# A change to a kernel

A Trainium2 kernel in raw Bass for eight cores. Each change is traced through the code before it is run; then its result is given, and at the end why.

## The inputs

From the reference program:

~~~python
kernel_name = 'mk_prb_d1_jaxref_4096_321ca8'
def setup_inputs(seed: int = 0):
    np.random.seed(seed)
    _w = jnp.asarray
    def _L0_attn_setup():
        import jax, jax.numpy as jnp
        import numpy as np
        H = 4096
        NH = 32
        QR = 1536
        KVR = 512
        RD = 64
        ND = 128
        VD = 128
        QK = RD + ND
        EPS = 1e-06
        THETA = 10000.0
        B, S = (2, 1024)
        def rmsnorm(x, w):
            norm = jnp.sqrt(jnp.sum(x * x, axis=-1, keepdims=True)) * x.shape[-1] ** (-0.5)
            return x / (norm + EPS) * w
        def rope_cos_sin(seq_len):
            inv_freq = 1.0 / THETA ** (jnp.arange(0, RD, 2, dtype=jnp.float32) / RD)
            t = jnp.arange(seq_len, dtype=jnp.float32)
            freqs = jnp.outer(t, inv_freq)
            emb = jnp.concatenate([freqs, freqs], -1)
            return (jnp.cos(emb), jnpp_cos_sin_dummy() if False else jnp.sin(emb))
        def rotate_half(x):
            x1, x2 = jnp.split(x, 2, axis=-1)
            return jnp.concatenate([-x2, x1], axis=-1)
        key = jax.random.key(seed)
        ks = jax.random.split(key, 8)
        sc = 0.02
        return {'hidden_states': jax.random.normal(ks[0], (B, S, H), jnp.float32), 'w_qa': jax.random.normal(ks[1], (H, QR), jnp.float32) * sc, 'g_qa': jnp.ones((QR,), jnp.float32), 'w_qb': jax.random.normal(ks[2], (QR, NH * QK), jnp.float32) * sc, 'w_kva': jax.random.normal(ks[3], (H, KVR + RD), jnp.float32) * sc, 'g_kva': jnp.ones((KVR,), jnp.float32), 'w_kvb': jax.random.normal(ks[4], (KVR, NH * (ND + VD)), jnp.float32) * sc, 'w_o': jax.random.normal(ks[5], (NH * VD, H), jnp.float32) * sc}
    _L0_attn_in = _L0_attn_setup()
    def _L0_ffn_setup():
        import jax, jax.numpy as jnp
        import numpy as np
        OUT, IN, RANK = (4096, 4096, 1024)
        B, T = (4, 4096)
        key = jax.random.key(seed)
        kx, ku, ks, kv = jax.random.split(key, 4)
        x = jax.random.normal(kx, (B, T, IN), dtype=jnp.float32)
        U = jax.random.normal(ku, (OUT, RANK), dtype=jnp.float32) / np.sqrt(OUT)
        S = jax.random.uniform(ks, (RANK,), dtype=jnp.float32, minval=0.1, maxval=10.0)
        S = jnp.sort(S)[::-1]
        V = jax.random.normal(kv, (IN, RANK), dtype=jnp.float32) / np.sqrt(IN)
        return {'x': x, 'U': U, 'S': S, 'V': V}
    _L0_ffn_in = _L0_ffn_setup()
    _d = {
        "L0_attn_hidden_states": _L0_attn_in["hidden_states"],
        "L0_attn_w_qa": _L0_attn_in["w_qa"],
        "L0_attn_g_qa": _L0_attn_in["g_qa"],
        "L0_attn_w_qb": _L0_attn_in["w_qb"],
        "L0_attn_w_kva": _L0_attn_in["w_kva"],
        "L0_attn_g_kva": _L0_attn_in["g_kva"],
        "L0_attn_w_kvb": _L0_attn_in["w_kvb"],
        "L0_attn_w_o": _L0_attn_in["w_o"],
        "L0_ffn_U": _L0_ffn_in["U"],
        "L0_ffn_S": _L0_ffn_in["S"],
        "L0_ffn_V": _L0_ffn_in["V"],
    }
    _x0 = _d["L0_attn_hidden_states"]
    _d["L0_attn_hidden_states"] = jax.random.normal(jax.random.fold_in(jax.random.key(seed), 1), (2, 4096, 4096), dtype=_x0.dtype)
    del _x0
    return _d
~~~

## The kernel

This version passes the check below. Parts that the changes do not touch are left out, as marked.

~~~python
import math
import numpy as np
from contextlib import ExitStack
import concourse.bass as bass
import concourse.mybir as mybir
from concourse.bass_utils import run_bass_kernel_spmd
F32 = mybir.dt.float32
BF16 = mybir.dt.bfloat16
AF = mybir.ActivationFunctionType
ALU = mybir.AluOpType
AX = mybir.AxisListType
D, QR, KVR, NH, RANK = 4096, 1536, 512, 32, 1024
TO, TB = 1024, 4096
RD, ND, VD = 64, 128, 128
DC, QRC, KVC, RC = D // 128, QR // 128, KVR // 128, RANK // 128
TSB, TSO, NQC, KS, NJ = TB // 128, TO // 128, TO // 512, TB // 128, D // 512
KVW, HW, KW = KVR + RD, ND + RD, ND + VD
EPS_LN, EPS_RMS = 1e-5, 1e-6
SCALE = (ND + RD) ** (-0.5)
NW = QRC + RC
NB, BT = TB // 256, 256
NSLOT = 5
KVH = 290
KVP = 2 * KVH
T0 = TSB - TSO
def build_program():
    nc = bass.Bass("TRN2", target_bir_lowering=False)
    def din(name, shape):
        return nc.dram_tensor(name, list(shape), F32, kind="ExternalInput").ap()
    xb = din("xb", (NB, 128, DC * BT))
    x = din("x", (TO, D))
    wcols = din("wcols", (NW, 128, DC * 128))
    g_qa = din("g_qa", (QR,))
    w_qb = din("w_qb", (QR, NH * HW))
    w_kva = din("w_kva", (128, DC * KVW))
    g_kva = din("g_kva", (KVR,))
    w_kvb = din("w_kvb", (KVR, NH * KW))
    w_o = din("w_o", (NJ, 128, NH * 512))
# ... lines 39 to 46 left out
    out = nc.dram_tensor("out", [TO, D], F32, kind="ExternalOutput").ap()
    oT_st = nc.dram_tensor("oT_st", [NH, 128, TO], BF16, kind="Internal").ap()
    with ExitStack() as top:
        E = top.enter_context
        def sem(name):
            return E(nc.semaphore(name))
        def at(name, shape, dt, kb):
            return nc.alloc_sbuf_tensor_at(name, shape, dt, offset=16512 + int(kb * 1024))
# ... lines 55 to 58 left out
        ones_f32 = at("ones_f32", [128, 128], F32, 1.25)
# ... lines 60 to 67 left out
        NCONST = len(const_vals) + 5
# ... lines 69 to 77 left out
        dgr = at("dgr", [128, 128], F32, 35.03125)
        junk = at("junk", [128, 512], BF16, 35.53125)
        qsq = [at("qsq0", [128, 512], BF16, 36.53125), at("qsq1", [128, 512], BF16, 37.53125)]
        w_kva_bf = at("w_kva_bf", [128, DC * KVP], BF16, 46.53125)
        u = at("u", [128, KVP], F32, 82.8125)
        kvn_bf = [at(f"kvn_bf{j}", [128, KVR + 128], BF16, 85.125 + 1.25 * j) for j in range(2)]
        stat = at("stat", [128, 32], F32, 87.625)
        ropa = at("ropa", [128, RD], F32, 87.75)
        ropb = at("ropb", [128, RD], F32, 88)
        kd_a = at("kd_a", [128, 128], BF16, 88.25)
        X = at("X", [128, NSLOT * DC * BT], BF16, 90.53125)
        tab = at("tab", [128, NB * 256], BF16, 170.53125)
        wcol = [at(f"wcol{i}", [128, DC * 128], BF16, (178.53125, 186.53125, 154.53125, 162.53125)[i])
                for i in range(4)]
        mrB = at("mrB", [128, 2 * TO], F32, 194.53125)
        g_kvaB = at("g_kvaB", [128, KVR], F32, 202.53125)
        cwB = at("cwB", [128, KVP], F32, 204.53125)
        knopeT = [at("knopeT0", [128, TB], BF16, 154.53125), at("knopeT1", [128, TB], BF16, 90.53125)]
        V1h = [at("V1h0", [128, TB], BF16, 162.53125), at("V1h1", [128, TB], BF16, 98.53125)]
        PT = [at(f"PT{i}", [128, 1024], BF16, 106.53125 + 2 * i) for i in range(4)]
        qnopeT = [at(f"qnopeT{i}", [128, TO], BF16, 114.53125 + 2 * i) for i in range(2)]
        qropeM = [at(f"qropeM{i}", [128, TO], BF16, 118.53125 + 2 * i) for i in range(2)]
        qr = at("qr", [128, TO], BF16, 122.53125)
        qcos = at("qcos", [128, TO], BF16, 124.53125)
        qsin = at("qsin", [128, TO], BF16, 126.53125)
        qrot = at("qrot", [128, TO], BF16, 128.53125)
        sq = [at(f"sq{i}", [128, 1024], BF16, 130.53125 + 2 * i) for i in range(2)]
# ... lines 105 to 123 left out
        s_ps = [E(nc.psum_tensor(f"sps{i}", [128, 1024], F32)) for i in range(2)]
        av_ps = [E(nc.psum_tensor(f"avps{i}", [128, 512], F32)) for i in range(2)]
        f_ps = [E(nc.psum_tensor(f"fps{i}", [128, 512], F32)) for i in range(2)]
        kv_ps, gr_ps, kcn_ps, krp_ps, qu_ps = s_ps, f_ps, av_ps[0], av_ps[1], f_ps
        ssq_ps = s_ps[0]
        out_ps = [s_ps[k // 2][:, (k % 2) * 512:(k % 2) * 512 + 512] for k in range(4)]
        v_const, d_const, d_c32 = sem("v_const"), sem("d_const"), sem("d_c32")
        d_wk = [sem(f"d_wk{i}") for i in range(4)]
        d_x0 = [sem(f"d_x0_{i}") for i in range(4)]
        d_x = [sem(f"d_x{i}") for i in range(NSLOT)]
        t_kv, t_cw, v_cw = sem("t_kv"), sem("t_cw"), sem("v_cw")
        v_ssx, v_nm, v_nv, s_sd, v_r, v_u = (sem(n) for n in ("v_ssx", "v_nm", "v_nv", "s_sd", "v_r", "v_u"))
        v_ssu, s_t1, v_d, v_rd, v_s, v_kvn = (sem(n) for n in ("v_ssu", "s_t1", "v_d", "v_rd", "v_s", "v_kvn"))
        v_krs, v_ro, v_kro, v_dg = sem("v_krs"), sem("v_ro"), sem("v_kro"), sem("v_dg")
        t_kcn, t_krp, s_kct, s_krp, v_cen = sem("t_kcn"), sem("t_krp"), sem("s_kct"), sem("s_krp"), sem("v_cen")
        v_km, v_kda, t_kr2, v_kr2 = sem("v_km"), sem("v_kda"), sem("t_kr2"), sem("v_kr2")
        d_wcol = [sem(f"d_wcol{i}") for i in range(4)]
        d_cq = sem("d_cq")
        t_q, s_sq, v_raw, t_ssq = sem("t_q"), sem("s_sq"), sem("v_raw"), sem("t_ssq")
        s_rt, v_ra, v_re, v_ri, v_rB = sem("s_rt"), sem("v_ra"), sem("v_re"), sem("v_ri"), sem("v_rB")
        t_h, v_h = sem("t_h"), sem("v_h")
        d_wqn = [sem(f"d_wqn{i}") for i in range(2)]
        d_wqr = [sem(f"d_wqr{i}") for i in range(2)]
        d_wkv = [sem(f"d_wkv{i}") for i in range(2)]
        t_k, s_k, s_ksq, t_ks = sem("t_k"), sem("s_k"), sem("s_ksq"), sem("t_ks")
# ... lines 149 to 166 left out
        NST = 32
        def adds_done(g):
            return 15 * (g // 16) + max(g % 16, 1)
        def pairs(t):
            return t // 2 + 1
        QUNITS = [(0, 0), (1, 0), (2, 0), (0, 1), (1, 1), (2, 1)]
        QUNITS += [(c, hf) for c in range(3, QRC) for hf in range(NQC)]
        NQU = len(QUNITS)
        def chunk_done(e, i):
            if i < QRC:
                e.wait_ge(t_q, QUNITS.index((i, 1)) + 1)
            else:
                e.wait_ge(t_h, 2 * (i - QRC) + 2)
        def xslot(b):
            return (3 + b) % NSLOT
        def block_landed(e, b):
            e.wait_ge(d_x[xslot(b)], 32 * math.ceil(b / NSLOT))
        Xv = X[:].rearrange("p (s c n) -> p s c n", s=NSLOT, c=DC)
        def heads_stored(e, n):
            e.wait_ge(d_os[0], 16 * (n // 2))
            e.wait_ge(d_os[1], 16 * (n // 2))
        def store(e, n):
            j, tc, pb = n // TSO, n % TSO, n % 2
            e.wait_ge(v_out, n + 1)
            e.dma_start(out=out[tc * 128:(tc + 1) * 128, j * 512:(j + 1) * 512], in_=stage[pb][:]
                        ).then_inc(d_out[pb], 16)
        def sync_program(e):
            e.dma_start(out=ident_f32[:], in_=ident[:, :]).then_inc(d_c32, 16)
            e.dma_start(out=g_kvaB[:], in_=g_kva[None, :].broadcast_to((128, KVR))).then_inc(d_c32, 16)
            e.dma_start(out=g_qaT[:], in_=g_qa.rearrange("(c p) -> p c", p=128),
                        allow_slow_non_contiguous=True).then_inc(d_c32, 16)
            e.dma_start(out=SvT[:], in_=Sv.rearrange("(c p) -> p c", p=128),
                        allow_slow_non_contiguous=True).then_inc(d_c32, 16)
            for h in range(-1, NH):
                t = h + 1
# ... lines 202 to 246 left out
        def gpsimd_program(e):
            wk_dst = w_kva_bf[:].rearrange("p (c m) -> p c m", c=DC)
            for k in range(4):
# ... lines 250 to 253 left out
                e.dma_start(out=Xv[:, xslot(0), c, :],
                            in_=xb[0, :, 8 * k * BT:(8 * k + 8) * BT].rearrange("p (c n) -> p c n", c=8)
                            ).then_inc(d_x0[k], 16)
                if k == 0:
                    e.dma_start(out=ident_bf[:], in_=ident[:, :]).then_inc(d_const, 16)
# ... lines 259 to 261 left out
            for b in range(1, NB):
                s = xslot(b)
                if b >= NSLOT:
                    e.wait_ge(t_kv, 2 * (b - NSLOT) + 2)
                e.dma_start(out=Xv[:, s, :, :], in_=xb[b, :, :].rearrange("p (c n) -> p c n", c=DC)
                            ).then_inc(d_x[s], 16)
                e.dma_start(out=tab[:, b * 256:b * 256 + 256], in_=tabs[b, :, :]).then_inc(d_x[s], 16)
            def attention_weights(t):
                wb = t % 2
                e.dma_start(out=wkvb[wb][:].rearrange("p (c m) -> p c m", c=KVC),
                            in_=w_kvb[:, t * KW:(t + 1) * KW].rearrange("(c p) m -> p c m", p=128)
                            ).then_inc(d_wkv[wb], 16)
                e.dma_start(out=wqn[wb][:].rearrange("p (c m) -> p c m", c=QRC),
                            in_=w_qb[:, t * HW:t * HW + ND].rearrange("(c p) m -> p c m", p=128)
                            ).then_inc(d_wqn[wb], 16)
            def rotary_weights(k):
                for v in range(2):
                    e.dma_start(out=wqr[k % 2][:].rearrange("p (c m) -> p c m", c=QRC)[:, :, v * 64:v * 64 + 64],
                                in_=w_qb[:, (2 * k + v) * HW + ND:(2 * k + v) * HW + HW].rearrange("(c p) m -> p c m", p=128)
                                ).then_inc(d_wqr[k % 2], 16)
            for i in range(NW):
                if i == 2:
                    e.wait_ge(t_kv, 24)
                if i >= 4:
                    chunk_done(e, i - 4)
                e.dma_start(out=wcol[i % 4][:], in_=wcols[i, :, :]).then_inc(d_wcol[i % 4], 16)
                if i == 8:
                    e.wait_ge(v_kro, TSB)
                    attention_weights(0)
                    rotary_weights(0)
                if i == 18:
                    e.wait_ge(t_ssq, NQU)
                    e.dma_start(out=cosQ[:], in_=cosq[:, :]).then_inc(d_cq, 16)
                    e.dma_start(out=sinQ[:], in_=sinq[:, :]).then_inc(d_cq, 16)
            for t in range(1, NH):
                if t == 1:
                    chunk_done(e, 16)
                else:
                    e.wait_ge(t_v, (t - 1) * 8)
                attention_weights(t)
                if t % 2 == 0:
                    k = t // 2
                    if k >= 2:
                        e.wait_ge(t_qr, (k - 1) * 2)
                    rotary_weights(k)
            e.dma_start(out=uT[0][:], in_=uT_in[0, :, :]).then_inc(d_u[0], 16)
            e.wait_ge(t_v, NH * 8)
            e.wait_ge(t_av, (NH - 1) * NST)
            for k in range(4):
                c = slice(8 * k * 512, (8 * k + 8) * 512)
                e.dma_start(out=wo_buf[0][:, c], in_=w_o[0, :, c]).then_inc(d_wo0[k], 16)
            for j in range(1, NJ):
                wb = j % 2
                if j == 1:
                    e.wait_ge(t_av, NH * NST)
                    e.wait_ge(v_ls, 2 * NH)
                else:
                    e.wait_ge(t_out, (j - 1) * TSO)
                e.dma_start(out=wo_buf[wb][:], in_=w_o[j, :, :]).then_inc(d_wo[wb], 16)
                e.dma_start(out=uT[wb][:], in_=uT_in[j, :, :]).then_inc(d_u[wb], 16)
        def vector_program(e):
            e.memset(ones_bf[:], 1.0).then_inc(v_const, 1)
            e.memset(ones_f32[:], 1.0).then_inc(v_const, 1)
            e.memset(w_kva_bf[:].rearrange("p (c m) -> p c m", c=DC)[:, :, KVW:KVP], 1.0).then_inc(v_const, 1)
            for i, val in enumerate(const_vals):
                e.memset(const_sb[:, i:i + 1], val).then_inc(v_const, 1)
            e.memset(kvn_bf[0][:, KVW:], 0.0).then_inc(v_const, 1)
            e.memset(kvn_bf[1][:, KVR:KVW], 0.0).then_inc(v_const, 1)
            e.wait_ge(v_const, NCONST)
            def chain(it):
                S = 16 * (it % 2)
                nm, ssx, nv, sd, r = (stat[:, S + k:S + k + 1] for k in range(5))
                ssu, t1, d, rd, s = (stat[:, S + k:S + k + 1] for k in range(5, 10))
                t = (it + 8) % TSB
                cos = tab[:, it * 128:it * 128 + RD]
                sin = tab[:, it * 128 + RD:it * 128 + 2 * RD]
                kv = kv_ps[it % 2]
                e.wait_ge(t_kv, it + 1)
                if it >= 1:
                    e.wait_ge(v_krs, it)
                e.scalar_tensor_tensor(junk[:, 0:128], gr_ps[it % 2][:, 0:128], 1.0 / D, ident_f32[:],
                                       ALU.mult, ALU.mult, accum_out=ssx).then_inc(v_ssx, 1)
                e.tensor_scalar(nm, kv[:, 512 + KVW - KVH:512 + KVW - KVH + 1], -1.0 / D, None, ALU.mult
                                ).then_inc(v_nm, 1)
                e.wait_ge(v_ssx, it + 1)
                e.wait_ge(v_nm, it + 1)
                e.scalar_tensor_tensor(nv, nm, nm, ssx, ALU.mult, ALU.subtract).then_inc(v_nv, 1)
                e.scalar_tensor_tensor(u[:].rearrange("p (b n) -> p b n", b=2),
                                       cwB[:].rearrange("p (b n) -> p b n", b=2), nm,
                                       kv[:].rearrange("p (b n) -> p b n", b=2)[:, :, 0:KVH],
                                       ALU.mult, ALU.add).then_inc(v_u, 1)
                e.wait_ge(v_u, it + 1)
                e.scalar_tensor_tensor(junk[:], u[:, 0:KVR], 1.0, u[:, 0:KVR], ALU.mult, ALU.mult,
                                       accum_out=ssu).then_inc(v_ssu, 1)
                e.wait_ge(s_sd, it + 1)
                e.reciprocal(r, sd).then_inc(v_r, 1)
                e.wait_ge(v_r, it + 1)
                if it >= T0:
                    if it > T0:
                        e.wait_ge(t_krp, it)
                    e.tensor_scalar(dgm[:], ident_f32[:], nm, None, ALU.mult)
                    e.tensor_scalar(dgr[:], ident_f32[:], r, None, ALU.mult).then_inc(v_dg, 1)
                if it % 2 == 0 and it >= 2:
                    b = it // 2
                    block_landed(e, b)
                e.scalar_tensor_tensor(ropa[:], u[:, KVR:KVW], r, cos, ALU.mult, ALU.mult)
                e.scalar_tensor_tensor(ropb[:, 0:32], u[:, KVR + 32:KVW], r, sin[:, 0:32], ALU.mult, ALU.mult)
                e.scalar_tensor_tensor(ropb[:, 32:64], u[:, KVR:KVR + 32], r, sin[:, 32:64], ALU.mult, ALU.mult
                                       ).then_inc(v_ro, 1)
                e.wait_ge(s_t1, it + 1)
                e.tensor_scalar(d, t1, r, EPS_RMS, ALU.mult, ALU.add).then_inc(v_d, 1)
                e.wait_ge(v_d, it + 1)
                e.reciprocal(rd, d).then_inc(v_rd, 1)
                e.wait_ge(v_ro, it + 1)
                if it >= 2:
                    e.wait_ge(t_krp, it - 1)
                kr = kvn_bf[it % 2][:, KVR + RD * (it % 2):KVW + RD * (it % 2)]
                e.tensor_tensor(kr, ropa[:], ropb[:], ALU.add).then_inc(v_kro, 1)
                e.wait_ge(v_rd, it + 1)
                e.tensor_tensor(s, r, rd, ALU.mult).then_inc(v_s, 1)
                e.wait_ge(v_kro, it + 1)
                e.scalar_tensor_tensor(junk[:, 0:RD], kr, 1.0, kr, ALU.mult, ALU.mult,
                                       accum_out=krss[:, t:t + 1]).then_inc(v_krs, 1)
                e.wait_ge(v_s, it + 1)
                e.scalar_tensor_tensor(kvn_bf[it % 2][:, 0:KVR], u[:, 0:KVR], s, g_kvaB[:], ALU.mult, ALU.mult
                                       ).then_inc(v_kvn, 1)
            def centre(k, part):
                e.wait_ge(s_krp, T0 + 2 * k + 2)
                c = slice(part * DC // 2, (part + 1) * DC // 2)
                e.tensor_tensor(Xv[:, k, c, :], Xv[:, k, c, :],
                                mrB[:, k * BT:(k + 1) * BT][:, None, :].broadcast_to((128, DC // 2, BT)),
                                ALU.add).then_inc(v_cen, 1)
            e.wait_ge(d_c32, 64)
            e.wait_ge(d_const, 64)
            e.wait_ge(t_cw, 1)
            e.tensor_copy(cwB[:, 0:KVH], kcn_ps[:, 0:KVH]).then_inc(v_cw, 1)
            e.tensor_copy(cwB[:, KVH:KVP], krp_ps[:, 0:KVH]).then_inc(v_cw, 1)
            e.wait_ge(v_cw, 2)
            for it in range(TSB):
                chain(it)
                if it == T0 + 3:
                    centre(0, 0)
                    centre(0, 1)
                if it == T0 + 5:
                    centre(1, 0)
                    centre(1, 1)
                if it == T0 + 6:
                    centre(2, 0)
            centre(2, 1)
            for n, (qrc, hf) in enumerate(QUNITS):
                e.wait_ge(s_sq, n + 1)
                e.tensor_scalar(q_cnT[:, qrc * TO + hf * 512:qrc * TO + hf * 512 + 512], qu_ps[n % 2][:],
                                g_qaT[:, qrc:qrc + 1], None, ALU.mult).then_inc(v_raw, 1)
                if n == 0:
                    centre(3, 0)
                    centre(3, 1)
                if n == 4:
                    e.wait_ge(v_krs, TSB)
                    e.reduce_max(stat[:, 10:11], krss[:], axis=AX.X).then_inc(v_km, 1)
                    e.wait_ge(v_km, 1)
                    e.tensor_scalar(kd_a[:], ident_bf[:], stat[:, 10:11], None, ALU.mult).then_inc(v_kda, 1)
                if n == 8:
                    e.wait_ge(t_kr2, 1)
                    e.reduce_max(grow[:, 8:9], krp_ps[:, 128:256], axis=AX.X).then_inc(v_kr2, 1)
            e.wait_ge(v_kr2, 1)
            def rms(hf):
                c = slice(hf * 512, hf * 512 + 512)
                dev = mrB[:, TO + hf * 512:TO + hf * 512 + 512]
                e.wait_ge(s_rt, hf + 1)
                e.tensor_tensor(rstdB[:, c], rstdB[:, c], dev, ALU.mult).then_inc(v_ra, 1)
                e.wait_ge(v_ra, hf + 1)
                e.tensor_scalar(rstdB[:, c], rstdB[:, c], EPS_RMS, None, ALU.add).then_inc(v_re, 1)
                e.wait_ge(v_re, hf + 1)
                e.reciprocal(rstdB[:, c], rstdB[:, c]).then_inc(v_ri, 1)
                e.wait_ge(v_ri, hf + 1)
                e.tensor_tensor(rstdB[:, c], rstdB[:, c], dev, ALU.mult).then_inc(v_rB, 1)
            for n in range(RC * NQC):
                rc, hf = n // NQC, n % NQC
                e.wait_ge(t_h, n + 1)
                e.scalar_tensor_tensor(h1sT[:, rc * TO + hf * 512:rc * TO + hf * 512 + 512], qu_ps[n % 2][:],
                                       SvT[:, rc:rc + 1], mrB[:, TO + hf * 512:TO + hf * 512 + 512],
                                       ALU.mult, ALU.mult).then_inc(v_h, 1)
                if 1 <= n <= 2:
                    rms(n - 1)
            e.wait_ge(v_rB, 2)
            def row_sum(g):
                p, a = g % 16, acc[g // 16 % 2]
                e.wait_ge(s_exp, g + 1)
                if p == 1:
                    if g >= 32:
                        e.wait_ge(v_ls, g // 16 - 1)
                    e.tensor_tensor(a[:], PT[(g - 1) % 4][:], PT[g % 4][:], ALU.add).then_inc(v_add, 1)
                elif p > 1:
                    e.wait_ge(v_add, adds_done(g) - 1)
                    e.tensor_tensor(a[:], a[:], PT[g % 4][:], ALU.add).then_inc(v_add, 1)
                if p == 15:
                    f = g // 16
                    e.wait_ge(v_add, adds_done(g))
                    if f >= 1:
                        e.wait_ge(t_l, f)
                    e.tensor_tensor(lsum[:], a[:, 0:512], a[:, 512:1024], ALU.add).then_inc(v_ls, 1)
            def head_out(f):
                h, qc = f // 2, f % 2
                e.wait_ge(s_rl, f + 1)
                e.wait_ge(t_av, (f + 1) * 16)
                if qc == 0 and h >= 2:
                    e.wait_ge(d_os[h % 2], 16 * (h // 2))
                e.tensor_tensor(oTs[h % 2][:, qc * 512:qc * 512 + 512], av_ps[qc][:], rl[:], ALU.mult
                                ).then_inc(v_o, 1)
            for h in range(-1, NH):
                t = h + 1
                for i in range(NST):
# ... lines 474 to 477 left out
                    if t < NH:
# ... lines 479 to 484 left out
                        if t % 2 == 0 and (i == 14 or i == 16):
# ... lines 486 to 488 left out
                            if n == 0 and t >= 2:
                                e.wait_ge(t_pm, t)
                                e.wait_ge(s_qsr, t // 2)
                            e.tensor_tensor(qr[:, c], f_ps[n][:], rstdB[:, c], ALU.mult).then_inc(v_qr, 1)
                        if i == 16:
                            e.wait_ge(t_ks, (t + 1) * 8)
                            e.reduce_max(kmax[:], av_ps[1][:, 0:32], axis=AX.X).then_inc(v_kx, 1)
                            e.wait_ge(v_kx, t + 1)
                            if t >= 1:
                                e.wait_ge(t_kb, t)
                            e.tensor_scalar(kdiag[:], ident_bf[:], kmax[:], None, ALU.mult).then_inc(v_kd, 1)
                        if t % 2 == 0:
                            if i == 17:
                                e.wait_ge(v_qr, t + 2)
                                if t == 0:
                                    e.wait_ge(d_cq, 32)
                                e.tensor_tensor(qcos[:], qr[:], cosQ[:], ALU.mult).then_inc(v_qc, 1)
                            if i == 22 or i == 24:
                                n = (i - 22) // 2
                                c = slice(n * 512, n * 512 + 512)
                                e.wait_ge(t_pm, t + n + 1)
                                e.tensor_tensor(qsin[:, c], av_ps[0][:], sinQ[:, c], ALU.mult).then_inc(v_pm, 1)
                            if i == 25:
                                e.wait_ge(v_pm, t + 2)
                                e.wait_ge(v_qc, t // 2 + 1)
                                if t >= 2:
                                    e.wait_ge(d_qra, 32 * (t // 2))
                                    e.wait_ge(d_qrb, 32 * (t // 2))
                                e.tensor_tensor(qrot[:], qcos[:], qsin[:], ALU.add).then_inc(v_rot, 1)
                        if i == 26:
                            e.wait_ge(t_kb, t + 1)
                            e.reduce_max(grow[:, 9:10], av_ps[0][:, 0:128], axis=AX.X).then_inc(v_kg, 1)
                            e.wait_ge(v_kg, t + 1)
                            e.tensor_tensor(grow[:, 12:13], grow[:, 9:10], grow[:, 8:9], ALU.add).then_inc(v_kk, 1)
                        if i == 28 or i == 30:
                            n = (i - 28) // 2
                            e.wait_ge(t_qq, t * 2 + n + 1)
                            e.reduce_max(grow[:, 10 + n:11 + n], av_ps[0][:], axis=AX.X).then_inc(v_qx, 1)
                        if i == 30:
                            e.wait_ge(v_qx, 2 * t + 2)
                            e.tensor_tensor(grow[:, 13:14], grow[:, 10:11], grow[:, 11:12], ALU.max).then_inc(v_qm, 1)
                            e.wait_ge(v_qm, t + 1)
                            e.wait_ge(v_kk, t + 1)
                            e.tensor_tensor(grow[:, 13:14], grow[:, 13:14], grow[:, 12:13], ALU.add).then_inc(v_gs, 1)
                            e.wait_ge(v_gs, t + 1)
                            e.tensor_scalar(grow[:, t % 2:t % 2 + 1], grow[:, 13:14], -0.5 * SCALE, None, ALU.mult
                                            ).then_inc(v_row, 1)
                    if h * NST + i >= 1:
# ... lines 537 to 539 left out
            for n in range(NJ * TSO):
# ... lines 541 to 543 left out
                if n >= 2:
                    e.wait_ge(d_out[pb], 16 * (n // 2))
                e.tensor_tensor(stage[pb][:], out_ps[n % 4], xres[pb][:], ALU.add).then_inc(v_out, 1)
        def scalar_program(e):
            e.wait_ge(v_const, NCONST)
            def keys_out(it):
                t = (it + 8) % TSB
                e.wait_ge(t_kcn, it + 1)
                e.activation(k_cnT[:].rearrange("p (c n) -> p c n", c=KVC)[:, :, t * 128:(t + 1) * 128],
                             kcn_ps[:].rearrange("p (c n) -> p c n", c=KVC), AF.Identity).then_inc(s_kct, 1)
                e.wait_ge(t_krp, it + 1)
                r = slice(RD * (it % 2), RD * (it % 2) + RD)
                i = e.activation(ropeP[r, t // 2 * 128:t // 2 * 128 + 128], krp_ps[r, 0:128], AF.Identity)
                if it >= T0:
                    i = e.activation(mrB[:].rearrange("p (b n) -> p b n", b=2)[:, :, t * 128:(t + 1) * 128],
                                     krp_ps[:, 128:384].rearrange("p (b n) -> p b n", b=2), AF.Identity)
                i.then_inc(s_krp, 1)
            for it in range(TSB):
                S = 16 * (it % 2)
                if it >= 2:
                    keys_out(it - 2)
                e.wait_ge(v_nv, it + 1)
                e.activation(stat[:, S + 3:S + 4], stat[:, S + 2:S + 3], AF.Sqrt, scale=-1.0, bias=EPS_LN
                             ).then_inc(s_sd, 1)
                e.wait_ge(v_ssu, it + 1)
                e.activation(stat[:, S + 6:S + 7], stat[:, S + 5:S + 6], AF.Sqrt, scale=1.0 / KVR
                             ).then_inc(s_t1, 1)
            keys_out(TSB - 2)
            keys_out(TSB - 1)
            for n in range(NQU):
                e.wait_ge(t_q, n + 1)
                if n >= 2:
                    e.wait_ge(t_ssq, n - 1)
                e.activation(qsq[n % 2][:], qu_ps[n % 2][:], AF.Square).then_inc(s_sq, 1)
            e.wait_ge(t_ssq, NQU)
            for hf in range(NQC):
                c = slice(hf * 512, hf * 512 + 512)
                e.activation(rstdB[:, c], ssq_ps[:, c], AF.Sqrt, scale=1.0 / QR).then_inc(s_rt, 1)
            def recip(f):
                e.wait_ge(t_l, f + 1)
                if f >= 1:
                    e.wait_ge(s_rl, f)
                e.activation(lnl[:], f_ps[f % 2 == 0][:], AF.Ln).then_inc(s_ln, 1)
                e.wait_ge(s_ln, f + 1)
                if f >= 1:
                    e.wait_ge(v_o, f)
                e.activation(rl[:], lnl[:], AF.Exp, scale=-1.0).then_inc(s_rl, 1)
            for h in range(-1, NH):
                t = h + 1
                for i in range(NST):
# ... lines 594 to 600 left out
                    if t < NH:
# ... lines 602 to 615 left out
                        if i == 13:
                            e.wait_ge(v_qn, t * 2 + 2)
                            if t >= 1:
                                e.wait_ge(t_qq, t * 2)
                            e.activation(qsqn[:], qnopeT[t % 2][:], AF.Square).then_inc(s_qsn, 1)
                        if i == 17 and t % 2 == 0:
                            e.wait_ge(v_qr, t + 2)
                            if t >= 2:
                                e.wait_ge(t_qq, t * 2)
                            e.activation(qsqr[:], qr[:], AF.Square).then_inc(s_qsr, 1)
                        if i >= 18 and i % 2 == 0:
                            n = (i - 18) // 2
# ... lines 628 to 639 left out
                            e.wait_ge(v_row, h + 1)
                        e.activation(PT[g % 4][:], s_ps[g % 2][:], AF.Exp, scale=SCALE,
                                     bias=grow[:, h % 2:h % 2 + 1]).then_inc(s_exp, 1)
            recip(2 * NH - 1)
        def tensor_program(e):
            e.wait_ge(v_const, NCONST)
            def project(it, c):
                b, i2 = it // 2, it % 2
                xs = Xv[:, xslot(b), c, i2 * 128:i2 * 128 + 128]
                w = c * KVP
                first, last = c == 0, c == DC - 1
                e.matmul(kv_ps[i2][:, 0:KVH], xs, w_kva_bf[:, w:w + KVH], start=first, stop=last)
                e.matmul(kv_ps[i2][:, 512:512 + KVH], xs, w_kva_bf[:, w + KVH:w + KVP], start=first, stop=last)
                return e.matmul(gr_ps[i2][:, 0:128], xs, xs, start=first, stop=last)
            def to_keys(it):
                k = kvn_bf[it % 2]
                e.wait_ge(v_kvn, it + 1)
                if it >= 1:
                    e.wait_ge(s_kct, it)
                else:
                    e.wait_ge(d_const, 64)
                for c in range(KVC):
                    i = e.matmul(kcn_ps[:, c * 128:(c + 1) * 128], k[:, c * 128:(c + 1) * 128], ident_bf[:],
                                 start=(c == 0), stop=(c == KVC - 1), skip_group_check=True)
                i.then_inc(t_kcn, 1)
                if it >= 1:
                    e.wait_ge(s_krp, it)
                i = e.matmul(krp_ps[:, 0:128], k[:, KVR:KVR + 128], ident_bf[:], start=True, stop=True,
                             skip_group_check=True)
                if it >= T0:
                    e.wait_ge(v_dg, it - T0 + 1)
                    e.matmul(krp_ps[:, 128:256], ones_f32[:], dgm[:], start=True, stop=True, skip_group_check=True)
                    i = e.matmul(krp_ps[:, 256:384], ones_f32[:], dgr[:], start=True, stop=True,
                                 skip_group_check=True)
                i.then_inc(t_krp, 1)
            for k in range(4):
                e.wait_ge(d_wk[k], 16)
                e.wait_ge(d_x0[k], 16)
                for c in range(8 * k, 8 * k + 8):
                    for it in range(2):
                        i = project(it, c)
                        if c == DC - 1:
                            i.then_inc(t_kv, 1)
                    w = c * KVP
                    e.matmul(kcn_ps[:, 0:KVH], ones_bf[:], w_kva_bf[:, w:w + KVH],
                             start=(c == 0), stop=(c == DC - 1))
                    i = e.matmul(krp_ps[:, 0:KVH], ones_bf[:], w_kva_bf[:, w + KVH:w + KVP],
                                 start=(c == 0), stop=(c == DC - 1))
            i.then_inc(t_cw, 1)
            for it in range(2, TSB):
                b = it // 2
                if it % 2 == 0:
                    block_landed(e, b)
                e.wait_ge(v_u, it - 1)
                for c in range(DC):
                    if c == DC // 2:
                        to_keys(it - 2)
                    i = project(it, c)
                i.then_inc(t_kv, 1)
            def unit(n, w, hf):
                for c in range(DC):
                    if n == 0 and c == 8:
                        to_keys(TSB - 2)
                    i = e.matmul(qu_ps[n % 2][:], w[:, c * 128:(c + 1) * 128], Xv[:, 2 * hf:2 * hf + 2, c, :],
                                 start=(c == 0), stop=(c == DC - 1), skip_group_check=True)
                return i
            def squares(n):
                qrc, hf = QUNITS[n]
                e.wait_ge(s_sq, n + 1)
                e.matmul(ssq_ps[:, hf * 512:hf * 512 + 512], ones_bf[:], qsq[n % 2][:], start=(qrc == 0),
                         stop=(qrc == QRC - 1), skip_group_check=True).then_inc(t_ssq, 1)
            for n, (qrc, hf) in enumerate(QUNITS):
                e.wait_ge(d_wcol[qrc % 4], 16 * (qrc // 4 + 1))
                if n < 2:
                    e.wait_ge(v_ssx, TSB - 1 + n)
                else:
                    e.wait_ge(v_raw, n - 1)
                if n == 0:
                    e.wait_ge(v_cen, 4)
                if n == QUNITS.index((0, 1)):
                    e.wait_ge(v_cen, 8)
                unit(n, wcol[qrc % 4], hf).then_inc(t_q, 1)
                if n == 0:
                    to_keys(TSB - 1)
                    e.wait_ge(v_u, TSB - 1)
                else:
                    squares(n - 1)
                if n == 6:
                    e.wait_ge(v_kda, 1)
                    e.wait_ge(s_krp, TSB)
                    e.matmul(krp_ps[:, 128:256], ones_bf[:], kd_a[:], start=True, stop=True,
                             skip_group_check=True).then_inc(t_kr2, 1)
            for n in range(RC * NQC):
                rc, hf = n // NQC, n % NQC
                i = QRC + rc
                e.wait_ge(d_wcol[i % 4], 16 * (i // 4 + 1))
                if n < 2:
                    e.wait_ge(v_raw, NQU - 1 + n)
                else:
                    e.wait_ge(v_h, n - 1)
                unit(NQU + n, wcol[i % 4], hf).then_inc(t_h, 1)
                if n == 0:
                    squares(NQU - 1)
            e.wait_ge(v_u, TSB)
            e.wait_ge(s_kct, TSB)
            e.wait_ge(v_kr2, 1)
            e.wait_ge(s_rt, NQC)
# ... lines 747 to 787 left out
            def sum_rows(f):
                e.wait_ge(v_ls, f + 1)
                e.matmul(f_ps[f % 2 == 0][:], ones_bf[:], lsum[:], start=True, stop=True).then_inc(t_l, 1)
            for h in range(-1, NH):
                t = h + 1
                w = t % 2
                for i in range(NST):
                    if h >= 0 and i % 2 == 0:
                        scores(h * NST + i)
                    if t < NH:
# ... lines 798 to 875 left out
                        if t % 2 == 0 and (i == 20 or i == 22):
# ... lines 877 to 882 left out
                            e.matmul(av_ps[0][:], perm2_bf[:], qr[:, n * 512:n * 512 + 512], start=True, stop=True,
                                     skip_group_check=True).then_inc(t_pm, 1)
                        if i == 24:
                            e.wait_ge(v_kd, t + 1)
# ... lines 887 to 890 left out
                            e.matmul(av_ps[0][:, 0:128], ones_bf[:], kdiag[:], start=True, stop=True,
                                     skip_group_check=True).then_inc(t_kb, 1)
                        if i == 26 or i == 28:
                            n = (i - 26) // 2
# ... lines 895 to 903 left out
                            e.matmul(av_ps[0][:], sel_bf[:, w * 128:w * 128 + 128], qsqr[:, c], start=False,
                                     stop=True, skip_group_check=True).then_inc(t_qq, 1)
                    if h * NST + i >= 2 and h >= 0:
                        av(h * NST + i - 2)
                    if i == 1 and h >= 1:
                        e.wait_ge(s_k, min(t, NH - 1) * 8 + (1 if t < NH else 8))
                        sum_rows(2 * h - 1)
                    if i == 17 and h >= 0:
# ... lines 912 to 915 left out
            def head_tokens(c, tc):
                src, k = (oTq, c) if c < 12 else (oTk, c - 12) if c < 28 else (oTc, c - 28) if c < 30 else (oTs[c - 30], 0)
                return src[:, k * TO + tc * 128:k * TO + tc * 128 + 128]
# ... lines 919 to 934 left out
            def ffn_part(n):
                j, tc = n // TSO, n % TSO
                if tc == 0:
                    e.wait_ge(d_u[j % 2], 16 * (j // 2 + 1))
                for rc in range(RC):
                    i = e.matmul(out_ps[n % 4], h1sT[:, rc * TO + tc * 128:rc * TO + tc * 128 + 128],
                                 uT[j % 2][:, rc * 512:(rc + 1) * 512], start=False, stop=(rc == RC - 1))
                return i
# ... lines 943 to 965 left out
def make_tables():
    t = np.arange(TB, dtype=np.float64)
    inv = 1.0 / (10000.0 ** (np.arange(0, RD, 2, dtype=np.float64) / RD))
    freqs = np.outer(t, inv)
    emb = np.concatenate([freqs, freqs], axis=-1)
    return np.cos(emb).astype(np.float32), np.sin(emb).astype(np.float32)
def make_consts():
    ident = np.eye(128, dtype=np.float32)
    perm2 = np.zeros((128, 128), dtype=np.float32)
    for o in (0, 64):
        for i in range(32):
            perm2[o + i + 32, o + i] = -1.0
            perm2[o + i, o + i + 32] = 1.0
    sel = np.zeros((128, 256), dtype=np.float32)
    sel[0:64, 0:128] = 1.0
    sel[64:128, 128:256] = 1.0
    return ident, perm2, sel
def make_in_map(weights, x_full, r):
# ... lines 984 to 991 left out
    m.update(xb=np.ascontiguousarray(xo).reshape(NB, 128, DC * BT),
             x=np.ascontiguousarray(x_full[own]),
             tabs=np.ascontiguousarray(tab.reshape(NB, 2, 128, 128).transpose(0, 2, 1, 3)).reshape(NB, 128, 256),
             cosq=np.tile(cos[own].T, (2, 1)), sinq=np.tile(sin[own].T, (2, 1)),
             ident=ident, perm2=perm2, sel=sel)
    return m
def by_partition(w):
    return np.ascontiguousarray(w.reshape(-1, 128, w.shape[1]).transpose(1, 0, 2)).reshape(128, -1)
def column_blocks(w):
    return np.stack([by_partition(w[:, j * 512:(j + 1) * 512]) for j in range(NJ)])
# ... lines 1002 to 1020 left out
    for core in range(8):
# ... lines 1022 to 1025 left out
    for core in range(8):
# ... lines 1027 to 1030 left out
~~~

## The check

Each version is built for the chip and then run in the instruction-level simulator with its race detector on. The run must end, and the outputs must be finite and agree with the reference within bounds. A version can fail by a data race, a semaphore race, a deadlock, NaN or inf, wrong values, a read of memory that it has not written, or a refusal by the build. The simulator fills memory that was never written with NaN and refuses most reads of bytes that still belong to an earlier tile.

## Change 1, to the kernel above

~~~diff
--- before.py
+++ after.py
@@ -23,6 +23,7 @@
 KVH = 290
 KVP = 2 * KVH
 T0 = TSB - TSO
+SC = 16
 def build_program():
     nc = bass.Bass("TRN2", target_bir_lowering=False)
     def din(name, shape):
@@ -87,8 +88,10 @@
         kd_a = at("kd_a", [128, 128], BF16, 88.25)
         X = at("X", [128, NSLOT * DC * BT], BF16, 90.53125)
         tab = at("tab", [128, NB * 256], BF16, 170.53125)
-        wcol = [at(f"wcol{i}", [128, DC * 128], BF16, (178.53125, 186.53125, 154.53125, 162.53125)[i])
+        wcol = [at(f"wcol{i}", [128, DC * 128], BF16, (154.53125, 162.53125, 178.53125, 186.53125)[i])
                 for i in range(4)]
+        sqx = [at(f"sqx{i}", [128, SC * 128], F32, 178.53125 + 8 * i) for i in range(2)]
+        sqs = [at(f"sqs{i}", [128, 128], F32, 88.5 + 0.5 * i) for i in range(2)]
         mrB = at("mrB", [128, 2 * TO], F32, 194.53125)
         g_kvaB = at("g_kvaB", [128, KVR], F32, 202.53125)
         cwB = at("cwB", [128, KVP], F32, 204.53125)
@@ -133,6 +136,7 @@
         d_x = [sem(f"d_x{i}") for i in range(NSLOT)]
         t_kv, t_cw, v_cw = sem("t_kv"), sem("t_cw"), sem("v_cw")
         v_ssx, v_nm, v_nv, s_sd, v_r, v_u = (sem(n) for n in ("v_ssx", "v_nm", "v_nv", "s_sd", "v_r", "v_u"))
+        s_sx, v_sx, v_sa = sem("s_sx"), sem("v_sx"), sem("v_sa")
         v_ssu, s_t1, v_d, v_rd, v_s, v_kvn = (sem(n) for n in ("v_ssu", "s_t1", "v_d", "v_rd", "v_s", "v_kvn"))
         v_krs, v_ro, v_kro, v_dg = sem("v_krs"), sem("v_ro"), sem("v_kro"), sem("v_dg")
         t_kcn, t_krp, s_kct, s_krp, v_cen = sem("t_kcn"), sem("t_krp"), sem("s_kct"), sem("s_krp"), sem("v_cen")
@@ -280,8 +284,10 @@
                                 in_=w_qb[:, (2 * k + v) * HW + ND:(2 * k + v) * HW + HW].rearrange("(c p) m -> p c m", p=128)
                                 ).then_inc(d_wqr[k % 2], 16)
             for i in range(NW):
+                if i == 0:
+                    e.wait_ge(t_kv, 24)
                 if i == 2:
-                    e.wait_ge(t_kv, 24)
+                    e.wait_ge(v_sx, TSB)
                 if i >= 4:
                     chunk_done(e, i - 4)
                 e.dma_start(out=wcol[i % 4][:], in_=wcols[i, :, :]).then_inc(d_wcol[i % 4], 16)
@@ -295,7 +301,7 @@
                     e.dma_start(out=sinQ[:], in_=sinq[:, :]).then_inc(d_cq, 16)
             for t in range(1, NH):
                 if t == 1:
-                    chunk_done(e, 16)
+                    chunk_done(e, 18)
                 else:
                     e.wait_ge(t_v, (t - 1) * 8)
                 attention_weights(t)
@@ -332,6 +338,7 @@
                 S = 16 * (it % 2)
                 nm, ssx, nv, sd, r = (stat[:, S + k:S + k + 1] for k in range(5))
                 ssu, t1, d, rd, s = (stat[:, S + k:S + k + 1] for k in range(5, 10))
+                sa = stat[:, S + 11:S + 12]
                 t = (it + 8) % TSB
                 cos = tab[:, it * 128:it * 128 + RD]
                 sin = tab[:, it * 128 + RD:it * 128 + 2 * RD]
@@ -344,8 +351,11 @@
                 e.tensor_scalar(nm, kv[:, 512 + KVW - KVH:512 + KVW - KVH + 1], -1.0 / D, None, ALU.mult
                                 ).then_inc(v_nm, 1)
                 e.wait_ge(v_ssx, it + 1)
+                e.scalar_tensor_tensor(sa, gr_ps[it % 2][:, 128:129], 1.0 / D, ssx, ALU.mult, ALU.add
+                                       ).then_inc(v_sa, 1)
+                e.wait_ge(v_sa, it + 1)
                 e.wait_ge(v_nm, it + 1)
-                e.scalar_tensor_tensor(nv, nm, nm, ssx, ALU.mult, ALU.subtract).then_inc(v_nv, 1)
+                e.scalar_tensor_tensor(nv, nm, nm, sa, ALU.mult, ALU.subtract).then_inc(v_nv, 1)
                 e.scalar_tensor_tensor(u[:].rearrange("p (b n) -> p b n", b=2),
                                        cwB[:].rearrange("p (b n) -> p b n", b=2), nm,
                                        kv[:].rearrange("p (b n) -> p b n", b=2)[:, :, 0:KVH],
@@ -385,12 +395,20 @@
                 e.wait_ge(v_s, it + 1)
                 e.scalar_tensor_tensor(kvn_bf[it % 2][:, 0:KVR], u[:, 0:KVR], s, g_kvaB[:], ALU.mult, ALU.mult
                                        ).then_inc(v_kvn, 1)
+            def square_sums(it):
+                e.wait_ge(s_sx, it + 1)
+                if it >= 2:
+                    e.wait_ge(t_kv, it - 1)
+                e.tensor_reduce(sqs[it % 2][:], sqx[it % 2][:].rearrange("p (c n) -> p n c", c=SC), AX.X, ALU.add
+                                ).then_inc(v_sx, 1)
             def centre(k, part):
                 e.wait_ge(s_krp, T0 + 2 * k + 2)
                 c = slice(part * DC // 2, (part + 1) * DC // 2)
                 e.tensor_tensor(Xv[:, k, c, :], Xv[:, k, c, :],
                                 mrB[:, k * BT:(k + 1) * BT][:, None, :].broadcast_to((128, DC // 2, BT)),
                                 ALU.add).then_inc(v_cen, 1)
+            square_sums(0)
+            square_sums(1)
             e.wait_ge(d_c32, 64)
             e.wait_ge(d_const, 64)
             e.wait_ge(t_cw, 1)
@@ -399,6 +417,8 @@
             e.wait_ge(v_cw, 2)
             for it in range(TSB):
                 chain(it)
+                if it + 2 < TSB:
+                    square_sums(it + 2)
                 if it == T0 + 3:
                     centre(0, 0)
                     centre(0, 1)
@@ -558,6 +578,19 @@
                     i = e.activation(mrB[:].rearrange("p (b n) -> p b n", b=2)[:, :, t * 128:(t + 1) * 128],
                                      krp_ps[:, 128:384].rearrange("p (b n) -> p b n", b=2), AF.Identity)
                 i.then_inc(s_krp, 1)
+            def squares(it):
+                b = it // 2
+                if b == 0:
+                    e.wait_ge(d_x0[0], 16)
+                    e.wait_ge(d_x0[1], 16)
+                else:
+                    block_landed(e, b)
+                if it >= 2:
+                    e.wait_ge(v_sx, it - 1)
+                e.activation(sqx[it % 2][:].rearrange("p (c n) -> p c n", c=SC),
+                             Xv[:, xslot(b), 0:SC, it % 2 * 128:it % 2 * 128 + 128], AF.Square).then_inc(s_sx, 1)
+            squares(0)
+            squares(1)
             for it in range(TSB):
                 S = 16 * (it % 2)
                 if it >= 2:
@@ -568,6 +601,8 @@
                 e.wait_ge(v_ssu, it + 1)
                 e.activation(stat[:, S + 6:S + 7], stat[:, S + 5:S + 6], AF.Sqrt, scale=1.0 / KVR
                              ).then_inc(s_t1, 1)
+                if it + 2 < TSB:
+                    squares(it + 2)
             keys_out(TSB - 2)
             keys_out(TSB - 1)
             for n in range(NQU):
@@ -649,8 +684,14 @@
                 w = c * KVP
                 first, last = c == 0, c == DC - 1
                 e.matmul(kv_ps[i2][:, 0:KVH], xs, w_kva_bf[:, w:w + KVH], start=first, stop=last)
-                e.matmul(kv_ps[i2][:, 512:512 + KVH], xs, w_kva_bf[:, w + KVH:w + KVP], start=first, stop=last)
-                return e.matmul(gr_ps[i2][:, 0:128], xs, xs, start=first, stop=last)
+                i = e.matmul(kv_ps[i2][:, 512:512 + KVH], xs, w_kva_bf[:, w + KVH:w + KVP], start=first, stop=last)
+                if c >= SC:
+                    i = e.matmul(gr_ps[i2][:, 0:128], xs, xs, start=(c == SC), stop=last)
+                if last:
+                    e.wait_ge(v_sx, it + 1)
+                    i = e.matmul(gr_ps[i2][:, 128:129], sqs[i2][:], ones_f32[:, 0:1], start=True, stop=True,
+                                 skip_group_check=True)
+                return i
             def to_keys(it):
                 k = kvn_bf[it % 2]
                 e.wait_ge(v_kvn, it + 1)
~~~

### Trace

1. The diff, in order.
   - `SC = 16`.
   - `wcol` slots are reordered: 0 and 1 move to 154.53/162.53 KiB, 2 and 3 to 178.53/186.53.
   - New `sqx[0..1]` (F32, 178.53/186.53) and `sqs[0..1]` (F32, 88.5/89.0).
   - New semaphores `s_sx`, `v_sx`, `v_sa`.
   - gpsimd: chunk 0 waits `t_kv` 24, chunk 2 waits `v_sx` 32, and t == 1 waits chunk 18 instead of 16.
   - `chain`: new op `sa` reads `gr_ps[it % 2][:, 128:129]`; `nv` uses `sa`.
   - Vector: new `square_sums`, twice up front and then after each `chain`.
   - Scalar: new `squares`, placed likewise.
   - `project`: the Gram matmul runs only for c >= 16, and a final one-column fp32 matmul writes `gr_ps` column 128.

2. Space. `sqx` is 16·128·4 = 8192 bytes each, so 178.53 to 194.53, ending where `mrB` starts. `tab` ends at 178.53. `kd_a` ends at 88.5, `sqs` spans 88.5 to 89.5, and `X` starts at 90.53. `sa` is `stat` column 11 or 27; the printed code uses 0 to 10 and 16 to 25. Nothing printed collides. Overlays in lines 105 to 123 are left out.

3. Do `wcol[0]` and `wcol[1]` overwrite live X? They cover 154.53 to 170.53, which is X slot 4. Slot 4 holds b = 1, 6, 11. Block 11 is it = 22, 23, and its tensor reads end at `t_kv` 24. Its scalar reads end earlier: `project(23, 31)` waits `v_sx` 24, and `square_sums(23)` waited `s_sx` 24. The `e.wait_ge(t_kv, 24)` at i == 0 therefore covers both readers. Own blocks 12 to 15 occupy slots 0 to 3.

4. Do `wcol[2]`, `wcol[3]` hit live `sqx`? `v_sx` 32 means every reduce has finished, and each reduce followed its scalar write. For t == 1, the 178.53 region's last chunk is now 18 (18 % 4 = 2), matching `chunk_done(e, 18)`. Which buffers lie there afterwards is not printed. `knopeT[0]` and `V1h[0]` overlay the slots of chunks 16 and 17; their sources are tensor products issued after all units, and matmuls complete in program order.

5. Is `sqx`/`sqs` double buffering ordered? `squares(2)` waits `v_sx` 1, so reduce 0 has read `sqx[0]`. `square_sums(2)` waits `t_kv` 1, raised by the returned last matmul, the one reading `sqs[0]`. For it = 31 the waits are `v_sx` 30 and `t_kv` 30. First reads: `d_x0[0]` and `d_x0[1]` cover chunks 0 to 15, exactly `0:SC`. Block 5 in slot 3 waits `d_x[3]` 32, its first use of that semaphore.

6. Deadlock? `project(it, 31)` needs `v_sx` it+1, from `square_sums(it)` after `chain(it-2)`, which needs `squares(it)` at the end of scalar trip it−2. That trip needs `v_ssu` it−1 from `chain(it-2)`. For it = 0 and 1 both are issued up front. At it > T0, `chain(it)` waits `t_krp` it from `to_keys(it-1)`, mid-way through `project(it+1)`, before that trip's `v_sx` wait at c = 31. At it = 31, `to_keys(30)` runs inside unit 0, which needs `wcol[0]` (available after `t_kv` 24), `v_ssx` 31 and `v_cen` 4. No cycle appears.

7. Does `centre` alter X before `squares` reads it? `centre(0, .)` follows `chain(27)` and `square_sums(29)` on Vector. Blocks 12's squares (24, 25) are already reduced. `centre(2, 0)` at it 30 follows block 14's squares 28, 29. Block 15 is centred only after `square_sums(31)`.

8. Arithmetic. The diagonal sum over c = 16..31 gives `ssx`; `sqs.T @ ones` gives, per token, the sum over partitions of squares for c = 0..15. `sa` adds both, scaled by 1/D. The column matmul's start=True clears written bits of the bank, not data, as the Trainium skill's page on PSUM states; the Gram group has ended, so its data stay. `sa` has one PSUM input. `ssx` and `sa` are each waited for before use. The positional order `AX.X, ALU.add` of `tensor_reduce` cannot be checked from the printed lines.

9. New reader of `gr_ps`: which wait protects it against the next writer? Before, `v_ssx` was posted by the last read of `gr_ps` in `chain`. Now `sa` reads `gr_ps[it % 2][:, 128:129]` after `e.wait_ge(v_ssx, it + 1)`, so `v_ssx` precedes the last read. In the block loop, tensor trip it waits `v_u` it−1, posted in `chain(it-2)` after the `v_sa` wait. For it = 2 that is `v_u` 1, after `sa` of chain 0; for it = 31, `v_u` 30, after chain 29. Those writes are covered.

10. The next writers are the query units: `qu_ps = f_ps = gr_ps`. Unit 0 writes `qu_ps[0][:]`, all 512 columns of `gr_ps[0]`, last read by `chain(30)`. Its waits are `d_wcol[0]` 16, `e.wait_ge(v_ssx, TSB - 1 + n)` = 31, and `v_cen` 4. `v_ssx` 31 comes from `chain(30)`'s first operation, before its `sa`. `v_cen` 4 comes after `chain(29)`. Earlier tensor waits give `v_u` 30 (chain 29), `v_sx` 32 (`square_sums(31)`, after chain 29) and `v_kvn` 30. None is posted after `sa` of chain 30. `to_keys(30)`, with `v_kvn` 31, comes only at c == 8, after eight matmuls of unit 0 have written the bank. `v_sa` is waited on only by Vector.

11. Is there another path? The DMA of chunk 0 waits only `t_kv` 24, and no scalar wait by tensor reaches chain 30 before c == 8. So after `v_ssx` 31, Vector's read of column 128 of `gr_ps[0]` and tensor's start=True write over the same column are unordered, in one bank and in every quadrant. The Trainium skill's PSUM page says a TensorE write and a VectorE read of one bank and quadrant at once collide without arbitration.

12. Unit 1, for comparison: it writes `gr_ps[1]`, last read by `chain(31)`. Before it, `to_keys(31)` waits `v_kvn` 32, posted after that `sa`. It is covered; only unit 0 is exposed.

13. Weighing: buffer moves, double buffering, wait cycles and arithmetic close on the printed lines. The open fault is the `v_ssx` wait at unit 0, now too early for the new read in `chain(30)`. It follows from the wait graph whatever the timing, so the race detector should meet it before output values matter. The forecast is a data race on the PSUM bank of `gr_ps[0]`.

Verdict before the run: it fails with a data race (chance of passing: 9 in 100).

### Result

The version failed with a data race.

~~~text
PsumBankConflict: PSUM bank conflict (core 0): PE WRITE(fps0) and the earlier DVE READ(fps0) both use PSUM bank 6, partitions 0-31, and nothing orders them: the earlier instruction is DVE instruction #540 and engine PE is only synchronized with DVE instructions through #538.
Prior Instruction I-1942 : DVE TensorScalarPtr out=[dt.float32@stat_70_set+11:[[32, 128], [1, 1]]] in=[dt.float32@fps0_set+128:[[512, 128], [1, 1]], 0.000244140625, dt.float32@stat_70_set+1:[[32, 128], [1, 1]]] op0=AluOpType.mult reverse0=False op1=AluOpType.add reverse1=False apply_transpose=False is_tensor_scalar_addr=False is_scalar_tensor_tensor=True is_tensor_tensor_scan=False negate_second_output=False  update:S[v_sa]++1
Current Instruction I-16313 :  PE Matmult out=[dt.float32@fps0_set:[[512, 128], [1, 512]]] in=[dt.bfloat16@X_74_set:[[40960, 128], [8192, 2], [1, 256]], dt.bfloat16@wcol0_76_set:[[4096, 128], [1, 128]]] start_tensor_calc=True stop_tensor_calc=False tile_size=(128, 128) tile_position=(0, 0) 
~~~

## Trying a fix

Step 10 found this fault. In the message, DVE #540 is the `sa` read of `chain(30)`, posting `v_sa`; PE is ordered only through #538, the `v_ssx` read. Matmult I-16313 is unit 0 writing `fps0`. The repair makes that write wait for `v_sa` 31.

~~~diff
--- before.py
+++ after.py
@@ -753,5 +753,5 @@
                 e.wait_ge(d_wcol[qrc % 4], 16 * (qrc // 4 + 1))
                 if n < 2:
-                    e.wait_ge(v_ssx, TSB - 1 + n)
+                    e.wait_ge(v_sa, TSB - 1 + n)
                 else:
                     e.wait_ge(v_raw, n - 1)
~~~

Chain `it` posts `v_sa` `it + 1`, so units 0 and 1 wait for 31 and 32, after both reads of their bank. No cycle appears: `sa` needs only `v_ssx` beyond what the old wait needed, and nothing from the query units. Block-loop writes are already held by `v_u`. The remaining risk is a fault the race hid: an overlay in a left-out line, the `tensor_reduce` argument order or a value bound. Chance of passing: 88 in 100.

The patched version passed the check.

The run confirms that the patched version passes the whole check, and with it the left-out overlays and the argument order that the forecast kept open; it was not run on a chip. The one changed line cures the fault and adds no more order than needed: unit 0 gives up only its overlap with `nm` and `sa` of chain 30. Unit 1 was already ordered by `to_keys(31)`. The printed lines show no other place to mend.

## Why change 1 failed

The deciding rule, from the Trainium skill's PSUM page, is that a TensorE write and a VectorE read of one bank and quadrant must be ordered, whichever columns they touch. Before the change the diagonal read that posts `v_ssx` was the last read of the Gram bank, so the wait on that semaphore protected it. The page reports such collisions as unarbitrated, with wrong data read, so the result on a chip could be wrong when the two overlap.

The trace in hindsight. The forecast was right. Steps 9 to 11 decided it: they followed the new read to unit 0 and found no other path before c == 8. Step 12 holds: `to_keys(31)` waits `v_kvn` 32 before unit 1. Step 2 left the overlays of lines 105 to 123 open, step 4 the later users of the 178.53 region, and step 8 the argument order of `tensor_reduce`; the patched version keeps all three, so the check accepts them.

To carry over. When a change adds a later read of a PSUM bank, find the next writer of that bank under every alias and check that a wait before that write is on the increment of the new last reader, or on one ordered after that read (as `v_kvn` 32 is for unit 1), and not only on the increment of the old one.
